# A change to a kernel

A Trainium2 kernel in raw Bass. Each change is traced through the code before it is run; then its result is given, and at the end why.

## The inputs

From the reference program:

~~~python
kernel_name = 'mk_gnn_preln_d4_gnn_r8_3448a7'
~~~

The reference program's inputs, by name, type and shape:

~~~text
x: float32 [12500, 16]
src: int32 [412500]
dst: int32 [412500]
edge_attr_16: float32 [412500, 16]
edge_attr_6: float32 [412500, 6]
edge_attr_8: float32 [412500, 8]
edge_type_90: int32 [412500]
edge_weight: float32 [412500]
node_vec1: float32 [12500, 1]
L0_gnn_weight: float32 [16]
L0_gnn_self_loop_weight: float32 []
L1_gnn_W_msg_tp: float32 [16, 8, 16]
L1_gnn_W_msg_lin: float32 [16, 16]
L1_gnn_W_upd_tp: float32 [16, 16, 16]
L1_gnn_W_upd_lin: float32 [16, 16]
L2_gnn_Ws: float32 [16, 16]
L2_gnn_Wa: float32 [1, 48]
L2_gnn_weight: float32 [30, 16, 16]
L2_gnn_w_comp: float32 [90, 30]
L3_gnn_kW1: float32 [6, 128]
L3_gnn_kb1: float32 [128]
L3_gnn_kW2: float32 [128, 128]
L3_gnn_kb2: float32 [128]
L3_gnn_kW3: float32 [128, 256]
L3_gnn_kb3: float32 [256]
L3_gnn_root_W: float32 [4, 16, 16]
L3_gnn_root_b: float32 [4, 16]
~~~

## The kernel

This version passes the check below. Parts that the changes do not touch are left out, as marked.

~~~python
from contextlib import ExitStack, contextmanager
import numpy as np
import concourse.bass as bass
from concourse import mybir
F32 = mybir.dt.float32
I32 = mybir.dt.int32
BF16 = mybir.dt.bfloat16
F16 = mybir.dt.float16
F8 = mybir.dt.float8e4
ALU = mybir.AluOpType
ACT = mybir.ActivationFunctionType
AX = mybir.AxisListType.X
P = 128
N = 12500
E = 412500
D = 16
NQ = -(-N // P)
NP_ = P * NQ
C = 12
G = 4
GROUPS = C // G
HALVES = 2
RING = 4
T = -(-E // (P * C * HALVES)) * C * HALVES
EP = P * T
TURNS = T // (C * HALVES)
DD = D * D
# ... lines 28 to 30 left out
TURN_GROUPS = HALVES * GROUPS
GE = G * P
# ... lines 33 to 40 left out
RANGE = NP_ // OWNERS
BANK = 4
RCOLS = RANGE // BANK
KT = -(-RANGE // P)
PIECES = 3
LAST = RANGE - (KT - 1) * P
# ... lines 47 to 52 left out
HOT = C - ADDED
# ... lines 54 to 56 left out
class Chain:
    def __init__(self, eng, sem, base=0):
        self.eng, self.sem, self.base, self.n = eng, sem, base, 0
    def step(self, ins):
        ins.then_inc(self.sem, 1)
        self.n += 1
        self.eng.wait_ge(self.sem, self.base + self.n)
# ... lines 64 to 75 left out
def bcast(ap, axis, n):
    v = ap.unsqueeze(axis)
    return v.broadcast_to([n if k == axis else s for k, s in enumerate(v.shape)])
def build(nc, a, out):
    with ExitStack() as ctx:
        def sb(name, shape, dt=F32, where=ctx):
            return where.enter_context(nc.sbuf_tensor(unique(nc, name), shape, dt))
# ... lines 83 to 127 left out
        b3 = sb("b3", [P, DD])
# ... lines 129 to 148 left out
        SB = dict(locals())
# ... lines 150 to 231 left out
    c.step(dve.scalar_tensor_tensor(out=rest, in0=whole, scalar=-float(base), in1=key, op0=ALU.mult, op1=ALU.add))
# ... lines 233 to 321 left out
def rows_and_weights(nc, a, SB):
    with ExitStack() as ctx:
        def sb(name, shape, dt=F32):
            return ctx.enter_context(nc.sbuf_tensor(unique(nc, name), shape, dt))
# ... lines 326 to 335 left out
        p_col = ctx.enter_context(nc.psum_tensor(unique(nc, "p_col"), [P, 1], F32))
        with phase(nc, "rows_in", "types_in", "types_made", "rows_made", "rows_stored", "basis_in", "rep_made", "rel_summed",
# ... lines 338 to 341 left out
            def _(sp):
                sp.dma_start(ti[:, :], a["src_row"]).then_inc(rows_in, 16)
                sp.dma_start(types_i[:, :], a["edge_type_90"].rearrange("(p t) -> p t", p=P)).then_inc(types_in, 16)
                sp.wait_ge(rows_made, 1)
# ... lines 346 to 363 left out
            def _(pe):
# ... lines 365 to 369 left out
                mm = pe.matmul(p_col[:, :], wsr[:, :, :].rearrange("d o f -> d (o f)"), wa[:, 0:1], start=True, stop=True)
                mm.then_inc(rel_summed, 1)
            @block.vector
            def _(dve):
                c = Chain(dve, dve_step)
                dve.wait_ge(basis_in, 64)
                dve.tensor_copy(war[:, :, :], bcast(wa[:, :], 2, P)).then_inc(rep_made, 1)
                dve.tensor_copy(wsr[:, :, :], bcast(ws[:, :], 1, OWNERS)).then_inc(rep_made, 1)
# ... lines 378 to 385 left out
                dve.tensor_copy(range16[:, :], own[:, :]).then_inc(rows_made, 1)
# ... lines 387 to 389 left out
                for k in range(PIECES):
                    part = SB["wrel"][:, k, :].rearrange("r (o i) -> r i o", i=D)
                    c.step(dve.tensor_copy(part, back[:, :, :]))
                    if k < PIECES - 1:
                        c.step(dve.tensor_tensor(back[:, :, :], back[:, :, :], part, ALU.subtract))
def norm_by_vector(dve, c, SB, var_made, root_made):
# ... lines 396 to 399 left out
    c.step(dve.tensor_tensor(tmp3, x3, bcast(mean, 2, D), ALU.subtract))
# ... lines 401 to 405 left out
    c.step(dve.tensor_tensor(tmp3, tmp3, bcast(inv, 2, D), ALU.mult))
# ... lines 407 to 410 left out
def layernorm(nc, SB):
    with phase(nc, "var_made", "root_made", "dve_step") as (block, var_made, root_made, dve_step):
        @block.vector
        def _(dve):
            norm_by_vector(dve, Chain(dve, dve_step), SB, var_made, root_made)
# ... lines 416 to 450 left out
def edge_pass(nc, a, SB, kind, table):
    W = 32 if kind == "relational" else 16
    F = 32 if kind == "relational" else 16
    X = {"weighted": 4, "relational": C // 4, "kernel_net": 0, "kernel_kept": 4}[kind]
    FW = D + 1 if kind == "relational" else D
    fold = SB["fold_rel"] if kind == "relational" else SB["fold"]
    XH = -(-X // 4)
    XC = X * P // max(XH, 1)
# ... lines 459 to 462 left out
    copies = kind != "kernel_net"
# ... lines 464 to 467 left out
    with ExitStack() as ctx:
        def sb(name, shape, dt=F32):
            return ctx.enter_context(nc.sbuf_tensor(unique(nc, name), shape, dt))
# ... lines 471 to 479 left out
        if X:
            tparts = sb("tparts", [P, PIECES, KT, P], BF16)
# ... lines 482 to 489 left out
        if kind == "weighted":
            weights = sb("weights", [P, T])
# ... lines 492 to 494 left out
        if kind in ("relational", "kernel_net"):
            prod = sb("prod", [P, 2, G * DD])
        if kind == "kernel_kept":
            prod = sb("prod", [P, C * DD])
            rows_p = [ps(f"rows_p{k}", [P, 512])[:, 0:J0 * W] for k in range(HALVES)]
            w_in = sb("w_in", [P, HALVES, GROUPS, G * DD])
        elif kind != "weighted":
            wmat = [ps(f"wmat{k}", [P, G * DD]) for k in range(2)]
# ... lines 503 to 505 left out
            attr = sb("attr", [P, HALVES, C * D])
            eprod = sb("eprod", [P, C * D])
            esum = sb("esum", [P, C])
            emix = sb("emix", [P, C])
        if kind == "kernel_net":
            attr = sb("attr", [EDIM, HALVES, CE])
            h1p = [ps(f"h1p{k}", [P, GE]) for k in range(2)]
            h2p = [ps(f"h2p{k}", [P, GE]) for k in range(2)]
# ... lines 514 to 525 stand in the diff
            got_in, got_used = ([S[f"{n}{r}"] for r in range(RING)] for n in ("got_in", "got_used"))
            attr_in, attr_used, stored, place_in, range_in = (
                [S[f"{n}0"], S[f"{n}1"]] for n in ("attr_in", "attr_used", "stored", "place_in", "range_in"))
            kept_out = [S[f"kept{n}"] for n in range(GROUPS)]
            w_landed = [S[f"w_in{n}"] for n in range(HALVES * GROUPS)]
            w_made, w_used, dve_step, out_made = S["w_made"], S["w_used"], S["dve_step"], S["out_made"]
            @block.sync
            def _(sp):
                def load_whole():
                    for t in range(0, NEAR, 2):
                        sp.dma_start(whole[:, t, :].rearrange("r (o f) -> r o f", o=OWNERS), table_v[t * P:(t + 1) * P, :, :]).then_inc(S["near_in"], 16)
                    for t in range(NEAR, KT - 1, 2):
                        sp.dma_start(whole[:, t, :].rearrange("r (o f) -> r o f", o=OWNERS), table_v[t * P:(t + 1) * P, :, :]).then_inc(S["far_in"], 16)
                    sp.wait_ge(S["whole_clear"], 1)
                    for s in range(PIECES):
                        sp.dma_start(whole[s * LAST:(s + 1) * LAST, KT - 1, :].rearrange("r (o f) -> r o f", o=OWNERS),
                                     table_v[(KT - 1) * P:RANGE, :, :]).then_inc(S["far_in"], 16)
                def load(k, r, q, at):
                    i, b = q * (RING // HALVES) + r // HALVES, r % HALVES
                    first = at is not None and at < HALVES
                    if not first:
                        if kind in ("relational", "kernel_net"):
# ... lines 548 to 551 left out
                    if kind == "kernel_net":
                        sp.dma_start(attr[:, b, :], a["edge_attr_6"][:, bass.ts(k, CE)]).then_inc(attr_in[b], 16)
                    if kind == "kernel_kept":
                        for g in range(GROUPS):
                            if not first:
                                sp.wait_ge(w_used, k * 2 - (1 if g < GROUPS - 1 else 0))
# ... lines 558 to 564 left out
                    if kind == "kernel_net" and (at is None or at >= 1):
# ... lines 566 to 570 left out
                def clear_added(y0, y1):
                    for y in range(y0, y1):
                        sp.dma_start(SB["added"][y][0:NP_, :].rearrange("(p n t) f -> p n (t f)", p=P, t=FILL),
                                     bcast(SB["zero_b"][:, 0:2 * FILL * D].bitcast(F32), 1, NQ // FILL)).then_inc(S["added_clear"], 16)
                        sp.dma_start(SB["added"][y][NP_:NP_ + P, :], SB["zero_b"][:, 0:2 * D].bitcast(F32)).then_inc(S["added_clear"], 16)
                def keep(k, b, i):
                    for g in range(GROUPS):
                        sp.wait_ge(S["w_copied"], k * GROUPS + g + 3)
                        sp.dma_start(SB["kept"][b][bass.ds(i * GROUPS + g, 1), :, :].rearrange("k p w -> (k p) w"),
                                     wcopy[:, g, :]).then_inc(kept_out[g], 16)
# ... lines 581 to 589 left out
                if kind == "weighted":
                    sp.dma_start(weights[:, :], a["edge_weight"]).then_inc(S["weights_in"], 16)
# ... lines 592 to 601 left out
                if kind == "kernel_net":
                    keep(CHUNKS - 1, 1, TURNS - 1)
                    for g in range(GROUPS):
                        sp.wait_ge(kept_out[g], CHUNKS * 16)
# ... lines 606 to 609 left out
                if kind == "weighted":
                    sp.wait_ge(S["added_clear"], 16 * 2 * ADDED)
            @block.gpsimd
            def _(pool):
                def chunk(k, r, q, at):
                    if at is None or at >= RING:
                        if kind == "kernel_kept":
                            pool.wait_ge(S["rows_made"], k - RING + 1)
# ... lines 618 to 624 left out
            def _(pe):
                def in_place_sums(b, shares, opening=False):
                    for q in shares:
                        for t in SHARES[q]:
                            if opening and t == NEAR:
                                pe.wait_ge(S["far_parts"], 1)
                            for s in range(PIECES if t < KT - 1 else 1):
                                for h in range(XH):
                                    mm = pe.matmul(in_place[b][:, h, :], tparts[:, s, t, :], place_hot[:, b, t, h * XC:(h + 1) * XC],
                                                   start=(t == 0 and s == 0), stop=(t == KT - 1))
                        if q == GROUPS - 1:
                            mm.then_inc(S["in_place_made"], 1)
                def in_row_sums(k, b, at=None):
                    if kind == "kernel_kept":
                        if at != 0:
                            pe.wait_ge(w_used, k * 2)
# ... lines 641 to 643 left out
                    for j in range(X):
                        mm = pe.matmul(in_row[b][:, j * FW:(j + 1) * FW], picked[:, j * P:(j + 1) * P], fold[:, :], start=True, stop=True)
                    mm.then_inc(S["in_row_made"], 1)
# ... lines 647 to 660 left out
                if X:
                    pe.wait_ge(S["near_parts"], 1)
# ... lines 663 to 667 left out
                if kind == "weighted":
                    pe.matmul(hist[:, :], SB["zero_b"][:, 0:P], SB["zero_b"][:, 0:NQ], start=True, stop=False, skip_group_check=True)
                    def weighted_chunk(k, b, at):
                        fetch_ahead(k, b, at)
                        pe.wait_ge(S["hot_made"], k + 1)
                        for j in range(C):
                            mm = pe.matmul(hist[:, :], ohp[:, b, j, :], ohq[:, b, j, :], start=False, stop=False, skip_group_check=True)
                        mm.then_inc(S["hot_used"], 1)
                    whole_turns(weighted_chunk)
# ... lines 677 to 682 stand in the diff
                                           start=(m == 0), stop=(m == len(moving_parts) - 1))
                    mm.then_inc(w_made, 1)
                if kind == "relational":
                    def relational_chunk(k, b, at):
                        pe.wait_ge(S["hot_made"], k + 1)
                        more = at is None or at + 1 < CHUNKS
                        for g in range(GROUPS):
                            if g == 0 and more:
                                pe.wait_ge(S["places_hot"], k + 2)
                            matrices(k * GROUPS + g, (b * GROUPS + g) % 2, onehot[:, b, g * GE:(g + 1) * GE],
                                     [SB["wrel"][:, m, :] for m in range(PIECES)])
# ... lines 694 to 702 left out
                def layer1(i, n):
                    b, g = divmod(n, GROUPS)
                    if g == 0:
                        pe.wait_ge(attr_in[b], (i + 1) * 16)
                    pe.wait_ge(S["h1_ready"], i * TURN_GROUPS + n + 1)
                    mm = pe.matmul(h1p[n % 2][:, :], SB["k1"][:, :], attr[:, b, g * GE:(g + 1) * GE], start=True, stop=True)
                    mm.then_inc(S["h1_made"], 1)
                def layer2(i, n):
                    pe.wait_ge(S["h1_ready"], i * TURN_GROUPS + n + 3)
                    pe.wait_ge(S["h2_ready"], i * TURN_GROUPS + n + 1)
                    pe.matmul(h2p[n % 2][:, :], SB["k2"][:, :], h1[:, n % 2, :], start=True, stop=True).then_inc(S["h2_made"], 1)
# ... lines 714 to 719 stand in the diff
                    layer1(i, 1)
                    layer2(i, 0)
                    for n in range(last):
                        if n + 2 < last:
                            layer1(i, n + 2)
                        if n + 1 < last:
                            layer2(i, n + 1)
                        layer3(i, n)
            @block.scalar
            def _(act):
                if kind == "kernel_net":
                    def gelu1(i, n):
                        act.wait_ge(S["h1_made"], i * TURN_GROUPS + n + 1)
                        act.wait_ge(S["h2_made"], i * TURN_GROUPS + n + 1)
                        act.activation(h1[:, n % 2, :], h1p[n % 2][:, :], ACT.Gelu_apprx_tanh, bias=SB["b1"][:, 0:1]).then_inc(S["h1_ready"], 1)
                    def gelu2(i, n):
# ... lines 736 to 741 stand in the diff
                        gelu1(i, 1)
                        gelu2(i, 0)
                        for n in range(last):
                            if n + 2 < last:
# ... lines 746 to 751 stand in the diff
                    if not first:
                        act.wait_ge(S["scanned"], k - 1)
                    act.activation(mask[:, b, :, :], bcast(contw[:, bass.ts(k, CW)], 1, F), ACT.Copy).then_inc(S["mask_made"], 1)
                def turn_out(k, b, i, first):
                    act.wait_ge(S["scanned"], k + 1)
                    if not first:
                        act.wait_ge(stored[b], i * 16)
                    act.activation(outb[:, b, :, :].rearrange("p j f -> p f j"), run[:, b, :, 1:CW], ACT.Copy).then_inc(out_made, 1)
                def rows_over(k, b, r, q, first):
                    act.wait_ge(got_in[r], (q + 1) * (16 * J0))
                    if not first:
                        act.wait_ge(w_used, k * 2 - 1)
                    act.activation(rows_p[b], got[:, r, 0:J0 * W], ACT.Copy).then_inc(S["rows_made"], 1)
# ... lines 765 to 768 left out
                def hot_rows(b, blocks=range(KT)):
                    for t in blocks:
                        ins = act.activation(place_hot[:, b, t, :], place_b[:, b, :], ACT.Abs_reciprocal_sqrt,
                                             bias=SB["far_lanes"][:, t:t + 1], scale=HOT_SLOPE, saturate=False)
                    if KT - 1 in blocks:
                        ins.then_inc(S["places_hot"], 1)
# ... lines 775 to 790 left out
                def load_whole():
                    for t in range(1, NEAR, 2):
                        act.dma_start(whole[:, t, :].rearrange("r (o f) -> r o f", o=OWNERS), table_v[t * P:(t + 1) * P, :, :]).then_inc(S["near_in"], 16)
                    for t in range(NEAR + 1, KT - 1, 2):
                        act.dma_start(whole[:, t, :].rearrange("r (o f) -> r o f", o=OWNERS), table_v[t * P:(t + 1) * P, :, :]).then_inc(S["far_in"], 16)
                load_whole()
                if kind == "weighted":
                    act.dma_start(SB["starts"][0:EP, :].rearrange("(p n t) f -> p n (t f)", p=P, n=CHUNKS),
                                  bcast(SB["zero_b"][:, 0:2 * C * D].bitcast(F32), 1, CHUNKS)).then_inc(S["cleared"], 16)
# ... lines 800 to 810 left out
                if kind == "weighted":
                    act.wait_ge(S["cleared"], 16)
            @block.vector
            def _(dve):
                early = 2
                if X:
                    dve.memset(whole[:, KT - 1, :], 0.0).then_inc(S["whole_clear"], 1)
                dve.memset(run[:, 1, :, :], 0.0).then_inc(S["run_cleared"], 1)
                dve.wait_ge(S["run_cleared"], 1)
                if kind != "weighted":
                    dve.sem_inc(w_used, 2)
# ... lines 822 to 827 stand in the diff
                        dve.wait_ge(w_made, (k - 1) * GROUPS)
                    dve.tensor_scalar(onehot[:, b, :], types[:, b, :], SB["iota_col"][0:RELS, 0:1], None, ALU.is_equal).then_inc(S["hot_made"], 1)
                def hot_places(i, b, first):
                    k = i * HALVES + b
                    if not first:
                        dve.wait_ge(S["hot_used"], i * HALVES + (b - 1))
                    for j in range(C):
                        t = bass.ds(k * C + j, 1)
                        dve.tensor_scalar(ohp[:, b, j, :], SB["iota_b"][:, :], SB["srange"][:, t], None, ALU.is_equal)
                        ins = dve.tensor_scalar(ohq[:, b, j, :], SB["iota_b"][:, 0:NQ], SB["splace"][:, t], None, ALU.is_equal)
                    ins.then_inc(S["hot_made"], 1)
# ... lines 839 to 854 left out
                def carry(k, b, c, at):
                    if at != 0:
                        dve.wait_ge(S["scanned"], k)
                    c.step(dve.tensor_copy(msg[:, b, :, 0:1], run[:, 1 - b, :, C:CW]))
                def scan(k, b, first):
                    dve.wait_ge(S["mask_made"], k + 1)
                    if not first:
                        dve.wait_ge(out_made, k - 1)
                    dve.tensor_tensor_scan(
                        run[:, b, :, :].rearrange("p f j -> p (f j)"), mask[:, b, :, :].rearrange("p f j -> p (f j)"),
                        msg[:, b, :, :].rearrange("p f j -> p (f j)"), 0.0, ALU.mult, ALU.add).then_inc(S["scanned"], 1)
# ... lines 866 to 870 left out
                def weighted_chunk(k, r, q, at):
                    i, b = q * (RING // HALVES) + r // HALVES, r % HALVES
                    first = at is not None and at < HALVES
                    c = Chain(dve, dve_step, base=k * 2)
# ... lines 875 to 883 left out
                    c.step(dve.tensor_tensor(msg[:, b, :, 1:CW], rows_v.rearrange("p j f -> p f j"), bcast(weights[:, bass.ts(k, C)], 1, F), ALU.mult))
# ... lines 885 to 887 left out
                def kept_chunk(k, r, q, at):
                    i, b = q * (RING // HALVES) + r // HALVES, r % HALVES
                    first = at is not None and at < HALVES
                    c = Chain(dve, dve_step, base=k * 3)
                    near, far = J0, X
                    prod_v = prod[:, :].rearrange("p (j o i) -> p j o i", j=C, o=D)
                    w_v = w_in[:, b, :, :].rearrange("p g (j o i) -> p (g j) o i", j=G, o=D)
                    dve.wait_ge(S["rows_made"], k + 1)
                    for g in range(GROUPS - 1):
                        dve.wait_ge(w_landed[b * GROUPS + g], i * 16 + 16)
                    dve.tensor_tensor(prod_v[:, 0:near, :, :], w_v[:, 0:near, :, :],
                                      bcast(rows_p[b].rearrange("p (j f) -> p j f", f=W), 2, D), ALU.mult).then_inc(w_used, 1)
# ... lines 900 to 904 left out
                    dve.tensor_tensor(prod_v[:, near:C, :, :], w_v[:, near:C, :, :],
                                      bcast(in_row[b].rearrange("p (j f) -> p j f", f=FW), 2, D), ALU.mult).then_inc(w_used, 1)
                    carry(k, b, c, at)
                    dve.wait_ge(w_used, k * 2 + 3)
                    c.step(dve.tensor_reduce(message_columns(b, 0, near), prod_v[:, 0:near, :, :], AX, ALU.add))
                    dve.wait_ge(w_used, k * 2 + 4)
# ... lines 911 to 913 left out
                def matrix_chunk(k, r, q, at):
                    i, b = q * (RING // HALVES) + r // HALVES, r % HALVES
                    first = at is not None and at < HALVES
                    c = Chain(dve, dve_step, base=k * per_chunk)
                    rows_v = got[:, r, :].rearrange("p (j f) -> p j f", f=W)
                    s0 = i * TURN_GROUPS + b * GROUPS
                    idx_ahead(k, r, q, at)
                    if kind == "kernel_net":
                        c.step(dve.tensor_copy(mask[:, b, :, :], bcast(contw[:, bass.ts(k, CW)], 1, F)))
                    else:
                        dve.wait_ge(attr_in[b], (i + 1) * 32)
                        av = attr[:, b, :].rearrange("p (j f) -> p j f", f=D)
                        c.step(dve.tensor_tensor(eprod[:, :].rearrange("p (j f) -> p j f", f=D), av, bcast(SB["wvec"][:, D:2 * D], 1, C), ALU.mult))
                        c.step(dve.tensor_reduce(esum[:, :], eprod[:, :].rearrange("p (j f) -> p j f", f=D), AX, ALU.add))
                    dve.wait_ge(got_in[r], (q + 1) * (16 * J0))
# ... lines 929 to 941 stand in the diff
                            dve.wait_ge(w_made, s0 + g + 1)
                            w = wmat[s2][:, :]
                        dve.tensor_tensor(
                            prod[:, s2, :].rearrange("p (j o i) -> p j o i", j=G, o=D),
                            w.rearrange("p (j o i) -> p j o i", j=G, o=D),
                            bcast(rows_v[:, g * G:(g + 1) * G, 0:D], 2, D), ALU.mult).then_inc(w_used, 1)
                    def reduce(g):
                        s2 = (b * GROUPS + g) % 2
                        dve.wait_ge(w_used, s0 + g + 1 + 2)
                        c.step(dve.tensor_reduce(message_columns(b, g * G, G),
                                                 prod[:, s2, :].rearrange("p (j o i) -> p j o i", j=G, o=D), AX, ALU.add))
                    product(0)
                    for g in range(1, GROUPS):
                        if kind == "relational" and g == GROUPS - -(-X // G):
                            fetch(k, b, r)
# ... lines 957 to 967 left out
                    if kind == "relational":
                        c.step(dve.tensor_tensor(msg[:, b, D:2 * D, 1:CW], msg[:, b, 0:D, 1:CW], bcast(emix[:, :], 1, D), ALU.mult))
                    if copies:
                        scan(k, b, first)
                    else:
# ... lines 973 to 975 left out
                        dve.sem_inc(S["scanned"], 1)
# ... lines 977 to 982 left out
                per_chunk = {"relational": GROUPS + 5, "kernel_net": GROUPS + 3}.get(kind, 0)
                chunk = {"weighted": weighted_chunk, "kernel_kept": kept_chunk}.get(kind, matrix_chunk)
                def split_blocks(c, t0, t1):
# ... lines 986 to 988 left out
                    for s in range(1, PIECES):
                        c.step(dve.tensor_tensor(left, left, tparts[:, s - 1, t0:t1, :], ALU.subtract))
                        ins = dve.tensor_copy(tparts[:, s, t0:t1, :], left)
                        if s < PIECES - 1 or t1 == KT:
                            c.step(ins)
                    return ins
                def split_table():
                    c = Chain(dve, S["whole_step"])
                    dve.wait_ge(S["near_in"], 16 * NEAR)
                    split_blocks(c, 0, NEAR).then_inc(S["near_parts"], 1)
                    dve.wait_ge(S["far_in"], 16 * (KT - 1 - NEAR + PIECES))
                    split_blocks(c, NEAR, KT)
                    for s in range(1, PIECES):
                        r = slice(s * LAST, (s + 1) * LAST)
                        ins = dve.tensor_copy(tparts[r, 0, KT - 1, :], tparts[r, s, KT - 1, :])
                    ins.then_inc(S["far_parts"], 1)
                dve.wait_ge(S["first_in"], 16)
                for k in range(EARLY):
                    next_idx(k, k, 0, k)
                if X:
                    split_table()
                    dve.sem_inc(S["fetched"], 2)
                    dve.sem_inc(S["picked_made"], 1)
# ... lines 1012 to 1017 stand in the diff
                rounds(dve, chunk)
                dve.wait_ge(S["scanned"], CHUNKS)
                dve.tensor_copy(tail[:, 0:F], run[:, HALVES - 1, :, C:CW].rearrange("p f j -> p (f j)"))
                if kind == "weighted":
                    dve.wait_ge(S["hot_used"], TURNS * HALVES)
                    dve.tensor_copy(SB["inv_deg"][:, :], hist[:, :])
def node_slots(nc, SB):
    deg, node_at, stat = SB["inv_deg"], SB["node_at"], SB["stat"]
    incl, has, t2 = stat[:, 0, :], stat[:, 1, :], stat[:, 2, :]
    with ExitStack() as ctx:
# ... lines 1028 to 1030 left out
        with phase(nc, "scanned", "offset", "dve_step") as (block, scanned, offset, dve_step):
            @block.tensor
            def _(pe):
                pe.wait_ge(scanned, 1)
                pe.matmul(off[:, :], SB["upper"][:, :], incl[:, NQ - 1:NQ], start=True, stop=True).then_inc(offset, 1)
            @block.vector
            def _(dve):
                c = Chain(dve, dve_step)
# ... lines 1039 to 1041 left out
                dve.tensor_tensor_scan(incl, ones[:, :], deg[:, :], 0.0, ALU.mult, ALU.add).then_inc(scanned, 1)
# ... lines 1043 to 1047 left out
                c.step(dve.tensor_tensor(incl, incl, deg[:, :], ALU.subtract))
                c.step(dve.scalar_tensor_tensor(out=incl, in0=incl, scalar=off[:, 0:1], in1=spare[:, :], op0=ALU.add, op1=ALU.subtract))
# ... lines 1050 to 1073 left out
def rows_unsorted(nc, a, SB, table):
# ... lines 1075 to 1077 left out
    FOURS = T // G
    with ExitStack() as ctx:
        def sb(name, shape, dt=F32):
            return ctx.enter_context(nc.sbuf_tensor(unique(nc, name), shape, dt))
        whole = sb("table_whole", [P, KT, P])
        parts = sb("table_cuts", [P, PIECES, KT, P], BF16)
# ... lines 1084 to 1090 left out
        found = sb("found", [P, G * D])
        in_place = ctx.enter_context(nc.psum_tensor(unique(nc, "in_place"), [P, GE], F32))
        in_row = ctx.enter_context(nc.psum_tensor(unique(nc, "in_row"), [P, 512], F32))
        with phase(nc, "zeroed", "table_in", "key_in", "hot_made", "placed", "picked_made", "rows_made", "found_made", "stored", "dve_step") as (
                block, zeroed, table_in, key_in, hot_made, placed, picked_made, rows_made, found_made, stored, dve_step):
# ... lines 1096 to 1100 left out
            def _(sp):
                def turn(k, first):
# ... lines 1103 to 1106 left out
                    sp.dma_start(starts_v[:, bass.ts(k, G * D)], found[:, :]).then_inc(stored, 16)
# ... lines 1108 to 1115 left out
            def _(pe):
                def turn(k, first):
                    pe.wait_ge(hot_made, k + 1)
                    for t in range(KT):
                        for s in range(PIECES):
                            mm = pe.matmul(in_place[:, :], parts[:, s, t, :], hot[:, t, :],
                                           start=(t == 0 and s == 0), stop=(t == KT - 1 and s == PIECES - 1))
                    mm.then_inc(placed, 1)
                    pe.wait_ge(picked_made, k + 1)
                    for j in range(G):
                        mm = pe.matmul(in_row[:, j * D:(j + 1) * D], picked[:, j * P:(j + 1) * P], SB["fold"][:, 0:D], start=True, stop=True)
                    mm.then_inc(rows_made, 1)
# ... lines 1128 to 1130 left out
            def _(dve):
                def turn(k, first):
                    c = Chain(dve, dve_step, base=k * 4 + 2 * PIECES - 1)
# ... lines 1134 to 1136 left out
                    for t in range(KT):
                        ins = dve.tensor_scalar(hot[:, t, :], place[:, :], SB["lanes"][:, t:t + 1], None, ALU.is_equal)
                    ins.then_inc(hot_made, 1)
# ... lines 1140 to 1142 left out
                    dve.wait_ge(rows_made, k + 1)
                    if not first:
                        dve.wait_ge(stored, k * 16)
                    dve.tensor_copy(found[:, :], in_row[:, 0:G * D]).then_inc(found_made, 1)
                    assert c.n == 4, c.n
                with when(dve, SB, True):
                    dve.memset(whole[:, KT - 1, :], 0.0).then_inc(zeroed, 1)
                    dve.wait_ge(table_in, 16 * KT)
                    c = Chain(dve, dve_step)
                    c.step(dve.tensor_copy(parts[:, 0, :, :], whole[:, :, :]))
                    for s in range(1, PIECES):
# ... lines 1154 to 1157 left out
def edge_pass_scatter(nc, a, SB):
    SPLITS = 3
    with ExitStack() as ctx:
        result = SB["rows"][:, 0:RANGE]
        def sb(name, shape, dt=F32):
            return ctx.enter_context(nc.sbuf_tensor(unique(nc, name), shape, dt))
# ... lines 1164 to 1179 left out
        before = agg_b[:, HALVES * ADDED * P:(HALVES + 1) * ADDED * P].rearrange("p (y q) -> p y q", y=ADDED)
# ... lines 1181 to 1199 left out
        with ExitStack() as pctx:
            acc = [pctx.enter_context(nc.psum_tensor(unique(nc, f"acc{k}"), [P, 512], F32)) for k in range(BANK)]
            xrep = [pctx.enter_context(nc.psum_tensor(unique(nc, f"xrep{k}"), [P, GE], F32)) for k in range(2)]
            msg = pctx.enter_context(nc.psum_tensor(unique(nc, "msg"), [P, 512], F32))
# ... lines 1204 to 1206 left out
            with phase(nc, *names) as (block, *sems):
# ... lines 1208 to 1221 left out
                def _(sp):
                    def load(k, b, i, at):
# ... lines 1224 to 1228 left out
                        sp.dma_start(attr[:, b, :], bcast(a["edge_attr_8"][:, bass.ts(k, CE)], 0, D)).then_inc(attr_in[b], 16)
# ... lines 1230 to 1252 left out
                def _(pool):
                    def add(k, b, i, at):
                        pool.wait_ge(S["rows_made"], k + 1)
# ... lines 1256 to 1269 left out
                def _(pe):
                    for k in range(BANK):
                        pe.matmul(acc[k][:, 0:RCOLS], SB["zero_b"][:, 0:P], SB["zero_b"][:, 0:RCOLS], start=True, stop=False, skip_group_check=True)
                    def repeat_rows(k, b, g, at):
# ... lines 1274 to 1277 left out
                        for j in range(G):
                            x_j = rows_r[:, b, g * G + j, :, :].rearrange("p f j -> p (f j)")
                            mm = pe.transpose(xrep[(b * GROUPS + g) % 2][:, j * P:(j + 1) * P], x_j, SB["ident"][:, :])
                        mm.then_inc(S["xrep_made"], 1)
                    def messages(k, b, g, at):
# ... lines 1283 to 1285 left out
                        for j in range(G):
                            t = g * G + j
                            mm = pe.matmul(msg[:, t * D:(t + 1) * D], outer[:, (b * GROUPS + g) % 2, j * P:(j + 1) * P], SB["w_msg"][:, :], start=True, stop=True)
                        mm.then_inc(S["msg_made"], 1)
                    def scatter(k, b, j):
# ... lines 1291 to 1293 left out
                        for s in range(SPLITS):
                            for c in range(BANK):
                                mm = pe.matmul(acc[c][:, 0:RCOLS], spread[:, b, j, s, :], hot[:, b, j, c * RCOLS:(c + 1) * RCOLS],
                                               start=False, stop=False, skip_group_check=True)
                        if j == HOT - 1:
                            mm.then_inc(S["scattered"], 1)
                    def sum_same(k, b, at):
                        pe.wait_ge(S["same_made"], k + 1)
                        if at is None or at >= 1:
                            pe.wait_ge(S["rows_made"], k)
                        for y in range(ADDED):
                            mm = pe.matmul(summed_v[:, y, :, :], same[:, b, y, :], parts_v[:, b, :, HOT + y, :], start=True, stop=True)
                        mm.then_inc(S["same_summed"], 1)
# ... lines 1307 to 1335 left out
                def _(act):
                    def take_starts(k, b, i, at):
# ... lines 1338 to 1340 left out
                        act.activation(stf[:, b, :, 1:CW], st[:, b, :].rearrange("p (j f) -> p f j", f=D), ACT.Copy).then_inc(S["turned"], 1)
                        act.activation(mask[:, b, :, :], bcast(contw[:, bass.ts(k, CW)], 1, D), ACT.Copy).then_inc(S["mask_made"], 1)
                    def repeat(k, b, at):
# ... lines 1344 to 1346 left out
                        act.activation(rows_r[:, b, :, :, :], bcast(rows_f[:, b, :, 1:CW].rearrange("p f t -> p t f"), 3, EDGE8), ACT.Copy).then_inc(S["repeated"], 1)
# ... lines 1348 to 1363 left out
                def _(dve):
                    dve.tensor_scalar(lower[:, :], SB["iota_row"][:, :], SB["iota_col"][:, 0:1], None, ALU.is_lt).then_inc(S["lower_made"], 1)
                    dve.wait_ge(S["lower_made"], 1)
                    def fill(k, b, c, at):
                        dve.wait_ge(S["mask_made"], k + 1)
# ... lines 1369 to 1396 left out
                    def spread_out(k, b, c, at):
# ... lines 1398 to 1401 left out
                        for s in range(SPLITS):
                            ins = dve.tensor_tensor(
# ... lines 1404 to 1427 left out
                    def take_rows(k, b):
                        dve.wait_ge(S["same_summed"], k + 1)
                        dve.tensor_reduce(add_rows[:, b, :].rearrange("p (y f) -> p y f", f=D),
                                          summed_v.rearrange("p y s f -> p y f s"), AX, ALU.add).then_inc(S["rows_made"], 1)
# ... lines 1432 to 1482 left out
def settle(nc, a, SB, sums, F, kind, table, depth=None):
    SPLITS = 3
    HOTS = 8
# ... lines 1486 to 1493 left out
    with ExitStack() as ctx:
        def sb(name, shape, dt=F32):
            return ctx.enter_context(nc.sbuf_tensor(unique(nc, name), shape, dt))
# ... lines 1497 to 1512 left out
        acc = [ctx.enter_context(nc.psum_tensor(unique(nc, f"acc{k}"), [P, 512], F32)) for k in range(BANK)]
        tp = [ctx.enter_context(nc.psum_tensor(unique(nc, f"tp{k}"), [P, 512], F32)) for k in range(2)]
        pz = [ctx.enter_context(nc.psum_tensor(unique(nc, f"pz{k}"), [P, 512], F32))[:, 0:P] for k in range(2)]
        with phase(nc, "carried", "fix_spread", "fix_summed", "fix_copied", "all_in", "root_turned_p", "root_turned_s", "root_mapped", "root_taken",
# ... lines 1517 to 1576 left out
            def _(pe):
                def part_sums(part):
                    def scatter(k, first):
                        pe.wait_ge(spread_made, part * CHUNKS + k + 1)
                        for j in range(C):
                            pe.wait_ge(hot_made, (part * CHUNKS + k) * C + j + 1)
                            for s in range(SPLITS):
                                for c in range(BANK):
                                    mm = pe.matmul(acc[c][:, 0:RCOLS], spread[:, j, s, :], hot[:, j % HOTS, c * RCOLS:(c + 1) * RCOLS],
# ... lines 1586 to 1617 left out
            def _(dve):
                def part_sums(part):
                    def prepare(k, first):
# ... lines 1621 to 1625 left out
                        for o in range(OWNERS):
                            ins = dve.tensor_scalar(owner[:, o, :], owner_f[:, :], float(o), None, ALU.is_equal)
# ... lines 1628 to 1633 left out
                        for s in range(SPLITS):
                            ins = dve.tensor_tensor(
# ... lines 1636 to 1650 left out
                    for c in range(BANK):
                        ins = dve.tensor_copy(result[:, c * RCOLS:(c + 1) * RCOLS], acc[c][:, 0:RCOLS])
# ... lines 1653 to 1703 left out
def node_update_1(nc, SB):
# ... lines 1705 to 1708 left out
    with ExitStack() as ctx:
        aggT = ctx.enter_context(nc.sbuf_tensor(unique(nc, "aggT"), [P, 2, P], F32))
        linT = ctx.enter_context(nc.sbuf_tensor(unique(nc, "linT"), [P, 2, P], F32))
# ... lines 1712 to 1717 left out
        pm = [ctx.enter_context(nc.psum_tensor(unique(nc, f"upm{k}"), [P, 4 * DD], F32)) for k in range(2)]
        with phase(nc, "turned", "turn_taken", "mapped", "map_taken", "w_made", "w_used", "reduced", "silu_made",
# ... lines 1720 to 1725 left out
            def _(pe):
# ... lines 1727 to 1735 left out
                def matrices(n, half):
# ... lines 1737 to 1740 left out
                    for q in range(4 * half, min(4 * half + 4, places)):
                        mm = pe.matmul(pm[half][:, (q % 4) * DD:(q % 4 + 1) * DD], linT[0:w, n % 2, :], SB["bd_upd"][0:w, q, :], start=True, stop=True)
# ... lines 1743 to 1922 left out
~~~

## The check

Each version is built for the chip and then run in the instruction-level simulator with its race detector on. The run must end, and the outputs must be finite and agree with the reference within bounds. A version can fail by a data race, a semaphore race, a deadlock, NaN or inf, wrong values, a read of memory that it has not written, or a refusal by the build. The simulator fills memory that was never written with NaN and refuses most reads of bytes that still belong to an earlier tile.

## Change 1, to the kernel above

~~~diff
--- before.py
+++ after.py
@@ -514,12 +514,16 @@
             h1 = sb("h1", [KDIM, 2, GE])
             h2 = sb("h2", [KDIM, 2, GE])
             wcopy = sb("wcopy", [P, GROUPS, G * DD])
+            bias_left = sb("bias_left", [P, DD])
+            bias_piece = sb("bias_piece", [P, PIECES, DD], BF16)
+            bias_rows = sb("bias_rows", [PIECES * LAST, 2, DD], BF16)
+            bias_pick = sb("bias_pick", [PIECES * LAST, P], BF16)
         names = ["weights_in", "first_in", "src_in", "idx_made", "got_in0", "got_in1", "got_in2", "got_in3",
                  "got_used0", "got_used1", "got_used2", "got_used3", "attr_in0", "attr_in1",
                  "attr_used0", "attr_used1", "w_made", "w_used", "h1_made", "h1_ready", "h2_made", "h2_ready",
                  "hot_made", "hot_used", "out_made", "stored0", "stored1", "dve_step", "run_cleared", "turn_open", "fetch_open",
                  "place_in0", "place_in1", "range_in0", "range_in1", "places_hot", "in_place_made", "picked_made", "in_row_made", "fetched",
-                 "added_clear", "kept0", "kept1", "kept2", "kept3", "mask_made", "scanned", "cleared", "w_copied", "rows_made", "whole_clear", "near_in", "far_in", "whole_step", "near_parts", "far_parts",
+                 "added_clear", "kept0", "kept1", "kept2", "kept3", "mask_made", "scanned", "cleared", "w_copied", "bias_made", "rows_made", "whole_clear", "near_in", "far_in", "whole_step", "near_parts", "far_parts",
                  "w_in0", "w_in1", "w_in2", "w_in3", "w_in4", "w_in5", "w_in6", "w_in7"]
         with phase(nc, *names) as (block, *sems):
             S = dict(zip(names, sems))
@@ -677,6 +681,15 @@
                     return
                 def matrices(s, s2, weights, moving_parts):
                     pe.wait_ge(S["w_copied"] if kind == "kernel_net" else w_used, s + 1)
+                    if kind == "kernel_net":
+                        for h in range(0, G, 2):
+                            pe.matmul(wmat[s2][:, h * DD:(h + 2) * DD], bias_pick[:, :], bias_rows[:, :, :].rearrange("p n d -> p (n d)"),
+                                      start=True, stop=False, skip_group_check=True)
+                            for j in range(h, h + 2):
+                                mm = pe.matmul(wmat[s2][:, j * DD:(j + 1) * DD], weights[:, j * P:(j + 1) * P], moving_parts[0],
+                                               start=False, stop=True, skip_group_check=True)
+                        mm.then_inc(w_made, 1)
+                        return
                     for j in range(G):
                         for m, moving in enumerate(moving_parts):
                             mm = pe.matmul(wmat[s2][:, j * DD:(j + 1) * DD], weights[:, j * P:(j + 1) * P], moving,
@@ -714,6 +727,7 @@
                 def layer3(i, n):
                     pe.wait_ge(S["h2_ready"], i * TURN_GROUPS + n + 3)
                     matrices(i * TURN_GROUPS + n, n % 2, h2[:, n % 2, :], [SB["k3"][:, :]])
+                pe.wait_ge(S["bias_made"], 1)
                 last = TURN_GROUPS
                 with pe.Fori(0, TURNS) as i:
                     layer1(i, 0)
@@ -736,6 +750,16 @@
                         act.wait_ge(S["h2_made"], i * TURN_GROUPS + n + 3)
                         act.wait_ge(w_made, i * TURN_GROUPS + n + 1)
                         act.activation(h2[:, n % 2, :], h2p[n % 2][:, :], ACT.Gelu_apprx_tanh, bias=SB["b2"][:, 0:1]).then_inc(S["h2_ready"], 1)
+                    def copy_out(i, n, first):
+                        b, g = divmod(n, GROUPS)
+                        act.wait_ge(w_made, i * TURN_GROUPS + n + 3)
+                        if not first or b:
+                            act.wait_ge(w_used, i * TURN_GROUPS + n)
+                        if not first:
+                            act.wait_ge(kept_out[g], i * 32 + 16 * b)
+                        elif b:
+                            act.wait_ge(kept_out[g], 16)
+                        act.activation(wcopy[:, g, :], wmat[n % 2][:, :], ACT.Copy).then_inc(S["w_copied"], 1)
                     def turn(i, first):
                         last = TURN_GROUPS
                         gelu1(i, 0)
@@ -746,6 +770,7 @@
                                 gelu1(i, n + 2)
                             if n + 1 < last:
                                 gelu2(i, n + 1)
+                            copy_out(i, n, first)
                     turns(act, turn)
                     return
                 def spread_mask(k, b, first):
@@ -822,6 +847,23 @@
                 if kind == "kernel_net":
                     for n in ("h1_ready", "h2_ready", "h2_made", "w_made", "w_copied"):
                         dve.sem_inc(S[n], 2)
+                def bias_as_rows():
+                    c = Chain(dve, S["whole_step"])
+                    c.step(dve.memset(bias_rows[:, :, :], 0.0))
+                    c.step(dve.memset(bias_pick[:, :], 0.0))
+                    c.step(dve.tensor_copy(bias_left[:, :], SB["b3"][:, :]))
+                    for s in range(PIECES):
+                        c.step(dve.tensor_copy(bias_piece[:, s, :], bias_left[:, :]))
+                        if s < PIECES - 1:
+                            c.step(dve.tensor_tensor(bias_left[:, :], bias_left[:, :], bias_piece[:, s, :], ALU.subtract))
+                    for s in range(PIECES):
+                        r = slice(s * LAST, s * LAST + 1)
+                        c.step(dve.memset(bias_pick[r, :], 1.0))
+                        for n in range(2):
+                            ins = dve.tensor_copy(bias_rows[r, n, :], bias_piece[r, s, :])
+                            if s < PIECES - 1 or n == 0:
+                                c.step(ins)
+                    ins.then_inc(S["bias_made"], 1)
                 def hot_relations(k, i, b, at):
                     dve.wait_ge(attr_in[b], (i + 1) * 32)
                     if at is None or at >= HALVES:
@@ -929,13 +971,6 @@
                     def product(g):
                         s2 = (b * GROUPS + g) % 2
                         if kind == "kernel_net":
-                            dve.wait_ge(w_made, s0 + g + 1 + early)
-                            if not first:
-                                dve.wait_ge(kept_out[g], i * 32 + 16 * b)
-                            elif b:
-                                dve.wait_ge(kept_out[g], 16)
-                            dve.tensor_tensor(wcopy[:, g, :].rearrange("p (j d) -> p j d", j=G), wmat[s2][:, :].rearrange("p (j d) -> p j d", j=G),
-                                              bcast(SB["b3"][:, :], 1, G), ALU.add).then_inc(S["w_copied"], 1)
                             dve.wait_ge(S["w_copied"], s0 + g + 1 + early)
                             w = wcopy[:, g, :]
                         else:
@@ -1012,6 +1047,8 @@
                     pick(0, 0, 0, first=True)
                 if kind == "relational":
                     hot_relations(0, 0, 0, 0)
+                if kind == "kernel_net":
+                    bias_as_rows()
                 dve.wait_ge(S["src_in"], 16)
                 if kind == "weighted":
                     dve.wait_ge(S["weights_in"], 16)
~~~

### Trace

1. The diff, in order.
 - Four SBUF tensors are added for `kernel_net`: `bias_left`, `bias_piece`, `bias_rows`, `bias_pick`. One semaphore, `bias_made`, is added.
 - PE `matrices` gains a `kernel_net` branch: a bias matmul per two places, then accumulating matmuls into `wmat[s2]`.
 - PE waits `bias_made` >= 1 before its loop.
 - ACT gains `copy_out`, from `wmat` to `wcopy`, incrementing `w_copied`, and calls it after `gelu2(i, n + 1)`.
 - DVE gains `bias_as_rows`. `product` loses its waits on `w_made` and `kept_out` and its add of `b3`.
 - DVE calls `bias_as_rows()` before waiting on `src_in`.

2. Constants. C=12 and G=4 give GROUPS=3 and TURN_GROUPS=6. NP_=12544. The `whole` rows are 128 wide, split as `(o f)` over D=16, so OWNERS=8. Then RANGE=1568, KT=13, LAST=32, and PIECES*LAST=96. Slices `s * LAST` start at partitions 0, 32 and 64, all quadrant starts.

3. Space. The additions are 1024 + 1536 + 1024 + 256 = 3840 bytes per partition. `kernel_kept` alone holds `w_in` at 24 KiB, `prod` at 12 KiB and `tparts` at about 10 KiB, while the printed large `kernel_net` buffers are `prod` 8, `attr` 12, `h1`/`h2` 8 and `wcopy` 12 KiB. Growth is small; the full total has left-out parts. PSUM is unchanged: `wmat` 4 banks, `h1p` 2, `h2p` 2.

4. Who writes the bias operands? Both `bias_rows` and `bias_pick` are memset over 96 partitions, then rows 0, 32 and 64 are set. `bias_left` is copied from `b3`, which the old code added on all 128 partitions, so rows 32 and 64 hold the bias too. Pieces 0, 1, 2 are cut with stepped subtractions; piece 2 needs no subtraction after it. Every instruction but the last goes through `c.step`, which waits for completion. The Trainium skill's VectorE page warns that its drain does not protect a same-engine read after write; these semaphore waits do. The last copy (s=2, n=1) carries `bias_made`, incremented once.

5. Is `whole_step` shared with another Chain? `split_table()` runs only `if X`, and X is 0 for `kernel_net`. The base of 0 is correct.

6. Bias matmul shapes: stationary [96, 128] bf16, moving [96, 512] bf16, output 512 fp32 columns. h=0 writes columns 0-511, h=2 columns 512-1023: one 2 KiB bank each. Each output row gets the sum of three bf16 pieces at rows 0, 32, 64 times 1.0, close to fp32 `b3`, twice over for two places.

7. Does a later start erase something? `start=True` on h=0 clears the bits of bank 0 and sets them on all 512 columns; j=0 and j=1 then use `start=False` over columns 0-255 and 256-511 and add. h=2 does the same in the next bank. The PSUM page of the skill says a first matmul clears only its own bank and that bits set this way make later ones accumulate, which is what is wanted. No column is visited by two places. All writers span the full output partitions, and `skip_group_check` is on each. PE matmuls complete in program order, so the increment on the j=3 matmul covers them.

8. `wmat` reuse. `matrices(s)` waits `w_copied` >= s+1 with 2 pre-added, so copies 0..s-2 are done. s=0: satisfied by the pre-increment. s=5: at least 4 copies, 0..3, and `wmat[1]` was last read by copy 3. ACT reads banks of the other half while PE writes, so no bank is shared.

9. Does ACT read finished data? `copy_out` waits `w_made` >= s+3; with 2 pre-added that is s+1 matrices, including s. For s=0 the value is 3.

10. `wcopy` reuse on three slots. Slot g was last read by product s-3. The wait `w_used` >= s with 2 pre-added means s-2 products, that is 0..s-3. At s=3 (first, b=1): >= 3 means product 0 done. At s=6 (i=1, n=0): >= 6 means products 0..3, and product 3 is the reader. At s=6(TURNS-1)+5 the same margin is exact. s=0..2 skip the wait and have no earlier reader.

11. The stores also read `wcopy`. The moved waits are `kept_out[g]` >= 32i+16b, that is 16 per earlier chunk; for first and b=1 it is 16. `keep` for chunk k waits `w_copied` >= 3k+g+3, which means copy 3k+g is complete. The next DMA on the same `kept_out[g]` cannot be issued before the copy that waited for the previous one, so partial counts do not mix.

12. `w_copied` now has two incrementers: DVE pre-adds 2, ACT adds per copy. Can they arrive unordered? ACT's first copy needs `w_made` >= 3, hence matrices 0, which waited `w_copied` >= 1. Only the DVE pre-increment can meet that. Ordered. `w_used` is still DVE only.

13. Cycle check. ACT per n: `gelu1(n+2)`, `gelu2(n+1)`, `copy_out(n)`. PE per n: `layer1(n+2)`, `layer2(n+1)`, `layer3(n)`. `gelu1(2)` needs layer1(2) and layer2(0), both before layer3(0). `gelu2(1)` needs `h2_made` >= 4, layer2(1), also before; and `w_made` >= 2, pre-added. `layer3(0)` needs `gelu2(0)` and then feeds `copy_out(0)`. Middle, n=3: `gelu2(4)` needs matrices 0..2; layer3(3) needs copies 0..1; copy 3 needs product 0, which needs copy 0 and gathered rows. At n=5 ACT only copies, and PE only runs layer3(5). No loop closes.

14. SP link. Layer1(3) needs the attributes of chunk 1 before matrices 1. PE's order already imposed that before copy 1, and `load` prints the attribute DMA ahead of the `kernel_net` branch with `at >= 1`. The call inside that branch is left out; moving the copy to ACT adds only the gelus, which step 13 places before it anyway.

15. DVE after removal. `product` waits `w_copied` >= s+3, copy s finished, which implies the matrices. Its `prod` half is protected by the stepped `reduce`. The kept-store wait belonged to the write that moved. PE's `bias_made` wait sits before its loop; DVE reaches `bias_as_rows` after `first_in` and the early index work, whose printed lines wait on nothing PE must produce.

16. Operands: ACT reads PSUM fp32 across two banks and writes SBUF fp32; PE reads bf16 in both operands of the bias matmul and the old fp32 in the rest.

17. Weighing. No fault was found. The riskiest access is ACT's write of `wcopy[:, g, :]` over the slot of product s-3, closed by `act.wait_ge(w_used, i * TURN_GROUPS + n)` together with the `kept_out` wait. What remains is risk in left-out lines. The forecast is a pass.

Verdict before the run: it passes the check (chance of passing: 88 in 100).

### Result

The version passed the check. It also gave the right result on a Trainium2 chip.

## Why change 1 passed

A near version failed with a data race:

~~~text
PsumBankConflict: PSUM bank conflict (core 0): Activation READ(wmat0_11655) and the earlier DVE READ(wmat0_11655) both use PSUM bank 0, partitions 0-31, and nothing orders them: the earlier instruction is DVE instruction #19711 and engine Activation is only synchronized with DVE instructions through #19708.
Prior Instruction I-12893 : DVE TensorTensor wait:S[w_made_11685]>=3 out=[dt.float32@prod_11654_set:[[2048, 128], [1, 1024]]] in=[dt.float32@wmat0_11655_set:[[1024, 128], [1, 1024]], dt.float32@got_11649_set:[[768, 128], [16, 4], [0, 16], [1, 16]]] op=AluOpType.mult  update:S[w_used_11686]++1
[cut]
~~~

From that version to this one:

~~~diff
--- before.py
+++ after.py
@@ -681,7 +681,6 @@
                     return
                 def matrices(s, s2, weights, moving_parts):
-                    pe.wait_ge(w_used, s + 1)
+                    pe.wait_ge(S["w_copied"] if kind == "kernel_net" else w_used, s + 1)
                     if kind == "kernel_net":
-                        pe.wait_ge(S["w_copied"], s + 1)
                         for h in range(0, G, 2):
                             pe.matmul(wmat[s2][:, h * DD:(h + 2) * DD], bias_pick[:, :], bias_rows[:, :, :].rearrange("p n d -> p (n d)"),
@@ -755,4 +754,6 @@
                         b, g = divmod(n, GROUPS)
                         act.wait_ge(w_made, i * TURN_GROUPS + n + 3)
+                        if not first or b:
+                            act.wait_ge(w_used, i * TURN_GROUPS + n)
                         if not first:
                             act.wait_ge(kept_out[g], i * 32 + 16 * b)
@@ -971,10 +972,12 @@
                         s2 = (b * GROUPS + g) % 2
                         if kind == "kernel_net":
-                            dve.wait_ge(w_made, s0 + g + 1 + early)
+                            dve.wait_ge(S["w_copied"], s0 + g + 1 + early)
+                            w = wcopy[:, g, :]
                         else:
                             dve.wait_ge(w_made, s0 + g + 1)
+                            w = wmat[s2][:, :]
                         dve.tensor_tensor(
                             prod[:, s2, :].rearrange("p (j o i) -> p j o i", j=G, o=D),
-                            wmat[s2][:, :].rearrange("p (j o i) -> p j o i", j=G, o=D),
+                            w.rearrange("p (j o i) -> p j o i", j=G, o=D),
                             bcast(rows_v[:, g * G:(g + 1) * G, 0:D], 2, D), ALU.mult).then_inc(w_used, 1)
                     def reduce(g):
~~~

The easiest place to break was `wmat[s2]`. Once ACT had `copy_out`, DVE's multiply had to stay off that PSUM buffer or be ordered with ACT's read of it. `product` still reads `w = wcopy[:, g, :]`, as it did before change 1, after `dve.wait_ge(S["w_copied"], s0 + g + 1 + early)`, so ACT is the only reader of `wmat` for `kernel_net`, and DVE reads the finished SBUF copy.

In the near version `product` waited on `w_made` and read `wmat[s2][:, :]`, while ACT's `copy_out` waited on the same `w_made` value. The message shows it: DVE #19711 waits `w_made` >= 3 and reads `wmat0`, Activation reads `wmat0`, both in bank 0, partitions 0-31, and ACT is synchronized with DVE only through #19708. The data are unchanged by either reader. The rule is about the bank: the Trainium skill's PSUM page states that ScalarE and VectorE reads of one bank and quadrant at once collide, and the message applies it. The near version on a chip: not run.

PE may refill `wmat` on `w_copied` alone, because the copy is its last reader. ACT may refill `wcopy[:, g, :]` because `act.wait_ge(w_used, i * TURN_GROUPS + n)` covers product s-3 and the `kept_out[g]` wait covers the store.

The trace in hindsight. The forecast was right. Steps 8, 10 and 15 decided it: `w_copied` guards the refill of `wmat`, `w_used` guards the slot of product s-3, and `product` waits for copy s. The trace never asked whether ACT and DVE could both read `wmat`; step 15 gave the wait that puts `product` after copy s but not its operand, `wcopy[:, g, :]`, which the change left as it was. Step 17 ranked the `wcopy` slot as riskiest, while the near version broke on `wmat`. Step 3 left the SBUF total unformed and step 14 rested on a left-out call; the pass settles that the build found space and that this run did not hang.

To carry over. When a PSUM evacuation moves from VectorE to ScalarE, list every remaining reader of that bank: two engines released by the same semaphore value, with nothing else ordering them, conflict in one bank and quadrant even if both only read.
